# Convolution stage: edge loads prefetched one trip ahead, output-buffer release moved onto the store's own semaphore, and the last mish step carried across trips on the Vector engine

A Trainium2 kernel in raw Bass, reviewed for correctness before it was run.

## The reference

~~~python
import numpy as np
import jax
import jax.numpy as jnp
def _softmax(x, axis=-1):
    return jax.nn.softmax(x, axis=axis)
def _gelu(x):
    return jax.nn.gelu(x, approximate=True)
def _silu(x):
    return jax.nn.silu(x)
def _sigmoid(x):
    return jax.nn.sigmoid(x)
def _layernorm(x, axis=-1, eps=1e-05):
    m = jnp.mean(x, axis=axis, keepdims=True)
    v = jnp.var(x, axis=axis, keepdims=True)
    return (x - m) / jnp.sqrt(v + eps)
def _scatter_add(tgt, idx, src, axis=0):
    return tgt.at[idx].add(src)
def _segment_sum(src, seg, n):
    return jax.ops.segment_sum(src, seg, n)
kernel_name = 'mk_gnn_ffn_d2_gnn_r8_b6f683'
def setup_inputs(seed: int=0):
    np.random.seed(seed)
    _w = jnp.asarray
    def _rec_inputs():
        import jax
        import jax.numpy as jnp
        _gk = jax.random.key(seed)
        x = -0.0003713 + 1 * jax.random.normal(jax.random.fold_in(_gk, 1), (6250, 256), jnp.float32)
        _s = jax.random.randint(jax.random.fold_in(_gk, 2), (50000,), 0, 6250, jnp.int32)
        _d = jax.random.randint(jax.random.fold_in(_gk, 3), (50000,), 0, 6250, jnp.int32)
        _loop = jnp.arange(6250, dtype=jnp.int32)
        src = jnp.concatenate([_s, _d, _loop])
        dst = jnp.concatenate([_d, _s, _loop])
        _o = jnp.argsort(dst, stable=True)
        src = src[_o]
        dst = dst[_o]
        edge_attr_256 = -8.513e-05 + 0.999844 * jax.random.normal(jax.random.fold_in(_gk, 12), (106250, 256), jnp.float32)
        edge_weight = jax.random.uniform(jax.random.fold_in(_gk, 13), (106250,), jnp.float32, 0.0, 1)
        node_vec1 = 0.00268188 + 1.0042 * jax.random.normal(jax.random.fold_in(_gk, 14), (6250, 1), jnp.float32)
        return (x, src, dst, edge_attr_256, edge_weight, node_vec1)
    x, src, dst, edge_attr_256, edge_weight, node_vec1 = _rec_inputs()
    def _L0_gnn_setup():
        import jax, jax.numpy as jnp
        import numpy as np
        N = 6250
        E = 200000
        NFEAT = 256
        NHID = 128
        def _graph_conv(x, W, b, edge_src, edge_dst, edge_weight, num_nodes):
            support = x @ W
            msgs = support[edge_src] * edge_weight[:, None]
            agg = jax.ops.segment_sum(msgs, edge_dst, num_segments=num_nodes)
            return agg + b
        key = jax.random.key(seed)
        ks = jax.random.split(key, 8)
        x = jax.random.normal(ks[0], (N, NFEAT), dtype=jnp.float32)
        edge_src = jax.random.randint(ks[1], (E,), 0, N, dtype=jnp.int32)
        edge_dst = jax.random.randint(ks[2], (E,), 0, N, dtype=jnp.int32)
        edge_weight = jax.random.uniform(ks[3], (E,), dtype=jnp.float32)
        W1 = jax.random.normal(ks[4], (NFEAT, NHID), dtype=jnp.float32) / np.sqrt(NFEAT)
        b1 = jax.random.normal(ks[5], (NHID,), dtype=jnp.float32) * 0.01
        W2 = jax.random.normal(ks[6], (NHID, NFEAT), dtype=jnp.float32) / np.sqrt(NHID)
        b2 = jax.random.normal(ks[7], (NFEAT,), dtype=jnp.float32) * 0.01
        return {'x': x, 'edge_src': edge_src, 'edge_dst': edge_dst, 'edge_weight': edge_weight, 'W1': W1, 'b1': b1, 'W2': W2, 'b2': b2}
    _L0_gnn_all = _L0_gnn_setup()
    _L0_gnn_in = {k: v for k, v in _L0_gnn_all.items() if k in ('W1', 'b1', 'W2', 'b2')}
    del _L0_gnn_all
    def _L0_ffn_setup():
        import jax, jax.numpy as jnp
        import numpy as np
        E, D, H, TOP_K = (6, 256, 256, 2)
        ROUTER_H = D // 2
        key = jax.random.key(seed)
        ks = jax.random.split(key, 12)
        s = 1.0 / np.sqrt(D)
        sh = 1.0 / np.sqrt(H)
        sr = 1.0 / np.sqrt(ROUTER_H)
        return {'features': jax.random.normal(ks[0], (8, 512, D), dtype=jnp.float32), 'router_w1': jax.random.uniform(ks[1], (D, ROUTER_H), jnp.float32, -s, s), 'router_b1': jnp.zeros((ROUTER_H,), jnp.float32), 'router_w2': jax.random.uniform(ks[2], (ROUTER_H, E), jnp.float32, -sr, sr), 'router_b2': jnp.zeros((E,), jnp.float32), 'expert_w1': jax.random.uniform(ks[3], (E, D, H), jnp.float32, -s, s), 'expert_b1': jnp.zeros((E, H), jnp.float32), 'expert_w2': jax.random.uniform(ks[4], (E, H, H), jnp.float32, -sh, sh), 'expert_b2': jnp.zeros((E, H), jnp.float32), 'expert_w3': jax.random.uniform(ks[5], (E, H, D), jnp.float32, -sh, sh), 'expert_b3': jnp.zeros((E, D), jnp.float32)}
    _L0_ffn_all = _L0_ffn_setup()
    _L0_ffn_in = {k: v for k, v in _L0_ffn_all.items() if k in ('router_w1', 'router_b1', 'router_w2', 'router_b2', 'expert_w1', 'expert_b1', 'expert_w2', 'expert_b2', 'expert_w3', 'expert_b3')}
    del _L0_ffn_all
    def _L1_gnn_setup():
        import jax, jax.numpy as jnp
        import numpy as np
        N_NODES, N_EDGES, D = (2500, 40000, 256)
        def mish(x):
            return x * jnp.tanh(jax.nn.softplus(x))
        key = jax.random.key(seed)
        ks = jax.random.split(key, 12)
        s = 1.0 / np.sqrt(D)
        return {'node_features': jax.random.normal(ks[0], (N_NODES, D), jnp.float32), 'edge_features': jax.random.normal(ks[1], (N_EDGES, D), jnp.float32), 'targets': jax.random.normal(ks[2], (N_NODES, 1), jnp.float32), 'src': jax.random.randint(ks[3], (N_EDGES,), 0, N_NODES), 'dst': jax.random.randint(ks[4], (N_EDGES,), 0, N_NODES), 'W_dense': jax.random.uniform(ks[5], (D, D), jnp.float32, -s, s), 'b_dense': jax.random.uniform(ks[6], (D,), jnp.float32, -s, s), 'W_edge': jax.random.uniform(ks[7], (D, D), jnp.float32, -s, s), 'b_edge': jax.random.uniform(ks[8], (D,), jnp.float32, -s, s), 'W_out': jax.random.uniform(ks[9], (D, D), jnp.float32, -s, s), 'b_out': jax.random.uniform(ks[10], (D,), jnp.float32, -s, s)}
    _L1_gnn_all = _L1_gnn_setup()
    _L1_gnn_in = {k: v for k, v in _L1_gnn_all.items() if k in ('W_dense', 'b_dense', 'W_edge', 'b_edge', 'W_out', 'b_out')}
    del _L1_gnn_all
    def _L1_ffn_setup():
        import jax, jax.numpy as jnp
        import numpy as np
        E = 8
        K = 2
        D = 256
        H = 512
        DOUT = 256
        EPS = 1e-05
        key = jax.random.key(seed)
        ks = jax.random.split(key, 9)
        s = 0.02
        return {'x': jax.random.normal(ks[0], (4, 1024, D), jnp.float32), 'gamma': 1.0 + 0.05 * jax.random.normal(ks[1], (D,), jnp.float32), 'beta': 0.05 * jax.random.normal(ks[2], (D,), jnp.float32), 'Wr': 0.01 * jax.random.normal(ks[3], (D, E), jnp.float32), 'br': jnp.zeros((E,), jnp.float32), 'W1': s * jax.random.normal(ks[4], (E, D, H), jnp.float32), 'b1': s * jax.random.normal(ks[5], (E, H), jnp.float32), 'W2': s * jax.random.normal(ks[6], (E, H, DOUT), jnp.float32), 'b2': s * jax.random.normal(ks[7], (E, DOUT), jnp.float32)}
    _L1_ffn_all = _L1_ffn_setup()
    _L1_ffn_in = {k: v for k, v in _L1_ffn_all.items() if k in ('gamma', 'beta', 'Wr', 'br', 'W1', 'b1', 'W2', 'b2')}
    del _L1_ffn_all
    return {'x': x, 'src': src, 'dst': dst, 'edge_attr_256': edge_attr_256, 'edge_weight': edge_weight, 'node_vec1': node_vec1, 'L0_gnn_W1': _L0_gnn_in['W1'], 'L0_gnn_b1': _L0_gnn_in['b1'], 'L0_gnn_W2': _L0_gnn_in['W2'], 'L0_gnn_b2': _L0_gnn_in['b2'], 'L0_ffn_router_w1': _L0_ffn_in['router_w1'], 'L0_ffn_router_b1': _L0_ffn_in['router_b1'], 'L0_ffn_router_w2': _L0_ffn_in['router_w2'], 'L0_ffn_router_b2': _L0_ffn_in['router_b2'], 'L0_ffn_expert_w1': _L0_ffn_in['expert_w1'], 'L0_ffn_expert_b1': _L0_ffn_in['expert_b1'], 'L0_ffn_expert_w2': _L0_ffn_in['expert_w2'], 'L0_ffn_expert_b2': _L0_ffn_in['expert_b2'], 'L0_ffn_expert_w3': _L0_ffn_in['expert_w3'], 'L0_ffn_expert_b3': _L0_ffn_in['expert_b3'], 'L1_gnn_W_dense': _L1_gnn_in['W_dense'], 'L1_gnn_b_dense': _L1_gnn_in['b_dense'], 'L1_gnn_W_edge': _L1_gnn_in['W_edge'], 'L1_gnn_b_edge': _L1_gnn_in['b_edge'], 'L1_gnn_W_out': _L1_gnn_in['W_out'], 'L1_gnn_b_out': _L1_gnn_in['b_out'], 'L1_ffn_gamma': _L1_ffn_in['gamma'], 'L1_ffn_beta': _L1_ffn_in['beta'], 'L1_ffn_Wr': _L1_ffn_in['Wr'], 'L1_ffn_br': _L1_ffn_in['br'], 'L1_ffn_W1': _L1_ffn_in['W1'], 'L1_ffn_b1': _L1_ffn_in['b1'], 'L1_ffn_W2': _L1_ffn_in['W2'], 'L1_ffn_b2': _L1_ffn_in['b2']}
def reference(x, src, dst, edge_attr_256, edge_weight, node_vec1, L0_gnn_W1, L0_gnn_b1, L0_gnn_W2, L0_gnn_b2, L0_ffn_router_w1, L0_ffn_router_b1, L0_ffn_router_w2, L0_ffn_router_b2, L0_ffn_expert_w1, L0_ffn_expert_b1, L0_ffn_expert_w2, L0_ffn_expert_b2, L0_ffn_expert_w3, L0_ffn_expert_b3, L1_gnn_W_dense, L1_gnn_b_dense, L1_gnn_W_edge, L1_gnn_b_edge, L1_gnn_W_out, L1_gnn_b_out, L1_ffn_gamma, L1_ffn_beta, L1_ffn_Wr, L1_ffn_br, L1_ffn_W1, L1_ffn_b1, L1_ffn_W2, L1_ffn_b2):
    import jax
    import jax.numpy as jnp
    def _L0_gnn_ref(x, edge_src, edge_dst, edge_weight, W1, b1, W2, b2):
        import jax, jax.numpy as jnp
        import numpy as np
        N = 6250
        E = 200000
        NFEAT = 256
        NHID = 128
        def _graph_conv(x, W, b, edge_src, edge_dst, edge_weight, num_nodes):
            support = x @ W
            msgs = support[edge_src] * edge_weight[:, None]
            agg = jax.ops.segment_sum(msgs, edge_dst, num_segments=num_nodes)
            return agg + b
        n = x.shape[0]
        h = _graph_conv(x, W1, b1, edge_src, edge_dst, edge_weight, n)
        h = jax.nn.relu(h)
        out = _graph_conv(h, W2, b2, edge_src, edge_dst, edge_weight, n)
        return out
    def _L0_ffn_ref(features, router_w1, router_b1, router_w2, router_b2, expert_w1, expert_b1, expert_w2, expert_b2, expert_w3, expert_b3):
        import jax, jax.numpy as jnp
        import numpy as np
        E, D, H, TOP_K = (6, 256, 256, 2)
        ROUTER_H = D // 2
        rh = jax.nn.relu(features @ router_w1 + router_b1)
        expert_logits = jax.nn.softmax(rh @ router_w2 + router_b2, axis=-1)
        top_w, top_i = jax.lax.top_k(expert_logits, TOP_K)
        routing_weights = jax.nn.softmax(top_w, axis=-1)
        h1 = jax.nn.relu(jnp.einsum('bsd,edh->bseh', features, expert_w1) + expert_b1)
        h2 = jax.nn.relu(jnp.einsum('bseh,ehf->bsef', h1, expert_w2) + expert_b2)
        expert_out = jnp.einsum('bsef,efo->bseo', h2, expert_w3) + expert_b3
        sel = jnp.take_along_axis(expert_out, top_i[:, :, :, None], axis=2)
        combined = jnp.sum(sel * routing_weights[..., None], axis=2)
        return combined
    def _L1_gnn_ref(node_features, edge_features, targets, src, dst, W_dense, b_dense, W_edge, b_edge, W_out, b_out):
        import jax, jax.numpy as jnp
        import numpy as np
        N_NODES, N_EDGES, D = (2500, 40000, 256)
        def mish(x):
            return x * jnp.tanh(jax.nn.softplus(x))
        x = mish(node_features @ W_dense.T + b_dense)
        y = mish(edge_features @ W_edge.T + b_edge)
        msg = jax.nn.relu(x[src] + y)
        agg = jax.ops.segment_sum(msg, dst, num_segments=node_features.shape[0])
        rst = x + agg
        return mish(rst @ W_out.T + b_out)
    def _L1_ffn_ref(x, gamma, beta, Wr, br, W1, b1, W2, b2):
        import jax, jax.numpy as jnp
        import numpy as np
        E = 8
        K = 2
        D = 256
        H = 512
        DOUT = 256
        EPS = 1e-05
        mu = jnp.mean(x, axis=-1, keepdims=True)
        var = jnp.mean(jnp.square(x - mu), axis=-1, keepdims=True)
        xn = (x - mu) * jax.lax.rsqrt(var + EPS) * gamma + beta
        logits = jnp.einsum('bsd,de->bse', xn, Wr) + br
        top_vals, top_idx = jax.lax.top_k(logits, K)
        w = jax.nn.softmax(top_vals, axis=-1)
        w_full = jnp.einsum('bsk,bske->bse', w, jax.nn.one_hot(top_idx, E, dtype=w.dtype))
        y = jnp.zeros(x.shape[:-1] + (DOUT,), x.dtype)
        for e in range(E):
            h = jax.nn.gelu(jnp.einsum('bsd,dh->bsh', xn, W1[e]) + b1[e], approximate=False)
            y_e = jnp.einsum('bsh,hd->bsd', h, W2[e]) + b2[e]
            y = y + y_e * w_full[..., e, None]
        return y
    x = x + _L0_gnn_ref(_layernorm(x, axis=-1), src, dst, edge_weight, L0_gnn_W1, L0_gnn_b1, L0_gnn_W2, L0_gnn_b2)
    x = x + _L0_ffn_ref(_layernorm(x, axis=-1)[None], L0_ffn_router_w1, L0_ffn_router_b1, L0_ffn_router_w2, L0_ffn_router_b2, L0_ffn_expert_w1, L0_ffn_expert_b1, L0_ffn_expert_w2, L0_ffn_expert_b2, L0_ffn_expert_w3, L0_ffn_expert_b3)[0]
    x = x + _L1_gnn_ref(_layernorm(x, axis=-1), edge_attr_256, node_vec1, src, dst, L1_gnn_W_dense, L1_gnn_b_dense, L1_gnn_W_edge, L1_gnn_b_edge, L1_gnn_W_out, L1_gnn_b_out)
    x = x + _L1_ffn_ref(_layernorm(x, axis=-1)[None], L1_ffn_gamma, L1_ffn_beta, L1_ffn_Wr, L1_ffn_br, L1_ffn_W1, L1_ffn_b1, L1_ffn_W2, L1_ffn_b2)[0]
    return x
_drawn_inputs = setup_inputs
def setup_inputs(seed=0):
    import zlib
    import numpy as np
    out = dict(_drawn_inputs(seed))
    spreads = {'L0_ffn_router_b1': (0.0, 0.8),
     'L0_ffn_router_b2': (0.0, 0.8),
     'L0_ffn_expert_b1': (0.0, 0.8),
     'L0_ffn_expert_b2': (0.0, 0.8),
     'L0_ffn_expert_b3': (0.0, 2.0),
     'L1_ffn_br': (0.0, 0.8)}
    factors = {'L0_gnn_b1': 8.0,
     'L0_gnn_b2': 8.0,
     'L0_ffn_router_w1': 6.074,
     'L0_ffn_router_w2': 6.162,
     'L0_ffn_expert_w1': 8.0,
     'L0_ffn_expert_w2': 8.0,
     'L0_ffn_expert_w3': 6.847,
     'L1_gnn_b_dense': 3.591,
     'L1_gnn_b_edge': 4.951,
     'L1_gnn_b_out': 30.902,
     'L1_ffn_gamma': 8.0,
     'L1_ffn_beta': 8.0,
     'L1_ffn_Wr': 8.0,
     'L1_ffn_W1': 8.0,
     'L1_ffn_b1': 64.0,
     'L1_ffn_W2': 8.0,
     'L1_ffn_b2': 187.185}
    for name, (base, spread) in spreads.items():
        noise = np.random.default_rng([zlib.crc32(name.encode()), seed]).standard_normal(out[name].shape)
        drawn = base * np.exp(spread * noise) if base else spread * noise
        out[name] = jnp.asarray(drawn.astype(out[name].dtype))
    for name, factor in factors.items():
        out[name] = (out[name] * factor).astype(out[name].dtype)
    return out
~~~

## The kernel before

This version passed the check below.

Parts that the change does not touch are left out, as marked.

~~~python
import concourse.bass as bass
from concourse import mybir
from contextlib import ExitStack
import numpy as np
FP32 = mybir.dt.float32
BF16 = mybir.dt.bfloat16
I32 = mybir.dt.int32
U32 = mybir.dt.uint32
ALU = mybir.AluOpType
ACT = mybir.ActivationFunctionType
AX = mybir.AxisListType
P = 128
D = 256
KD = D // P
HID = 128
N = 6250
T = 52
NP = T * P
TG = 4
G = T // TG
GN = TG * P
E = 106250
C = 840
CG = 4
EG = C // CG
EGP = EG // 2
SLOTS = 6
IT = EG // SLOTS
MISH = SLOTS // 2
W = 64
TW = NP + W
EPS = 1e-5
# ... lines 33 to 35 left out
HM = H1 // P
ZMAX = 20.0
# ... lines 38 to 44 left out
class Signals:
# ... lines 46 to 49 left out
    def __call__(self, name):
        self.made.append(self.nc.alloc_semaphore(self.prefix + name))
# ... lines 52 to 55 left out
class Chip:
    def __init__(self, nc, ctx, io):
        self.nc, self.io = nc, io
        sb = lambda name, shape, dt=FP32: ctx.enter_context(nc.sbuf_tensor(name, shape, dt))
# ... lines 60 to 62 left out
        self.dstrel = sb("dstrel", [P, C])
        self.weight = sb("weight_sb", [P, C])
        self.base = sb("base_row", [1, EG], I32)
        self.window = sb("window_row", [1, EG], I32)
        self.passes = sb("passes", [1, 1], I32)
        self.iota = sb("iota_sb", [P, W])
        self.ident = sb("ident_sb", [P, P])
        self.mv = sb("mv", [P, T, 2])
# ... lines 71 to 73 left out
        dram = lambda name, shape, dt=FP32: nc.dram_tensor(name, shape, dt, kind="Internal").ap()
        self.t1 = dram("support_table", (NP, HID))
        self.t2 = dram("hidden_table", (NP, HID))
        self.t3 = dram("node_table", (NP, D))
        self.mish_d = dram("edge_mish_table", (EG, P, CG, D))
        self.base_d = dram("base_dram", (EG,))
        self.span_d = dram("span_dram", (EG,))
def stage_setup(nc, c):
    io = c.io
    with ExitStack() as ctx:
        sb = lambda name, shape, dt=FP32: ctx.enter_context(nc.sbuf_tensor(name, shape, dt))
# ... lines 85 to 102 left out
        def _(sp):
            sp.dma_start(dst_g[:], io["dst_g"]).then_inc(dst_in, 16)
            sp.dma_start(dst_t[:], io["dst_t"]).then_inc(edges_in, 16)
            sp.dma_start(c.src[:], io["src_t"]).then_inc(x_in, 16)
            sp.dma_start(c.weight[:], io["weight_t"]).then_inc(x_in, 16)
            sp.dma_start(c.iota[:], io["iota"]).then_inc(x_in, 16)
            sp.dma_start(c.ident[:], io["ident"]).then_inc(x_in, 16)
            sp.dma_start(c.x[:], io["x"].rearrange("(t p) d -> p t d", p=P)).then_inc(x_in, 16)
# ... lines 111 to 120 left out
        def _(dve):
# ... lines 122 to 130 left out
            dve.wait_ge(spans_in, 48)
            by_chunk = lambda a, j: a[:].rearrange("p (g j) -> p j g", j=CG)[:, j, :]
            for j in range(CG):
                nc.vector.tensor_tensor(by_chunk(c.dstrel, j), by_chunk(dst_tf, j), base_bc[:], ALU.subtract)
# ... lines 135 to 140 left out
def stage_stats(nc, c, name):
    with ExitStack() as ctx:
        stats = ctx.enter_context(nc.sbuf_tensor(f"{name}_stats", [P, TG, 6], FP32))
        mv4 = ctx.enter_context(nc.sbuf_tensor(f"{name}_mv4", [P, TG, 2], FP32))
        dev = ctx.enter_context(nc.sbuf_tensor(f"{name}_dev", [P, T], FP32))
# ... lines 146 to 152 left out
        def _(dve):
            with dve.Fori(0, G) as g:
                for s in range(TG):
                    nc.vector.bn_stats(stats[:, s, :], c.x[:, bass.ds(g * TG + s, 1), :].rearrange("p a d -> p (a d)")).then_inc(stats_done, 1)
                take(dve, stats_done, TG)
                for s in range(TG):
                    nc.vector.bn_aggr(mv4[:, s, :], stats[:, s, :]).then_inc(mv_done, 1)
                take(dve, mv_done, TG)
                link(dve, nc.vector.tensor_copy(c.mv[:, bass.ds(g * TG, TG), :], mv4[:]), mv_done)
            dve.sem_inc(all_done, 1)
            dve.wait_ge(dev_done, 1)
            link(dve, nc.vector.reciprocal(c.rstd[:], dev[:]), mv_done)
            link(dve, nc.vector.tensor_tensor(dev[:], c.rstd[:], c.rstd[:], ALU.mult), mv_done)
            link(dve, nc.vector.scalar_tensor_tensor(dev[:], c.mv[:, :, 1], EPS, dev[:], ALU.add, ALU.mult), mv_done)
            link(dve, nc.vector.tensor_scalar(dev[:], dev[:], -0.5, 1.5, ALU.mult, ALU.add), mv_done)
            nc.vector.tensor_tensor(c.rstd[:], c.rstd[:], dev[:], ALU.mult)
        @block.scalar
        def _(act):
            act.wait_ge(all_done, 1)
            act.activation(dev[:], c.mv[:, :, 1], ACT.Sqrt, bias=c.eps[:]).then_inc(dev_done, 1)
def tokens(a, g, h):
    return a[..., bass.ds(g * GN + h * (GN // 2), GN // 2)]
def normalise(dve, nc, c, xn, g, h, xn_ready):
    for s in range(2):
        tile = bass.ds(g * TG + 2 * h + s, 1)
        last = nc.vector.tensor_scalar(xn[:, s, :], c.x[:, tile, :].rearrange("p a d -> p (a d)"),
                                       c.mv[:, tile, 0], c.rstd[:, tile], ALU.subtract, ALU.mult)
    last.then_inc(xn_ready, 1)
def transpose_half(nc, c, out, xn):
# ... lines 182 to 185 left out
def store_rows(sp, table, g, h, rows, rows_ready, rows_out, rows_free):
    take(sp, rows_ready[h])
    sp.dma_start(table[bass.ds(g * GN + h * (GN // 2), GN // 2), :].rearrange("(s p) d -> p s d", p=P),
                 rows[h][:]).then_inc(rows_out[h], 16)
def stage_support(nc, c):
    io = c.io
    with ExitStack() as ctx:
        sb = lambda name, shape, dt=FP32: ctx.enter_context(nc.sbuf_tensor(name, shape, dt))
        pb = lambda name, shape: ctx.enter_context(nc.psum_tensor(name, shape, FP32))
        sem = ctx.enter_context(Signals(nc))
        sem2 = lambda name: [sem(f"{name}{h}") for h in range(2)]
        w1 = sb("gw1", [P, KD, HID])
        xn = [sb(f"s_xn{h}", [P, 2, D]) for h in range(2)]
# ... lines 199 to 231 left out
                    take(act, pt_ready[h])
                    act.copy(xt[h][:], ps_t[h][:]).then_inc(xt_ready[h], 1)
        @block.tensor
        def _(pe):
            pe.wait_ge(w_in, 16)
            with pe.Fori(0, G) as g:
                for h in range(2):
                    take(pe, xn_ready[h])
                    transpose_half(nc, c, ps_t[h], xn[h]).then_inc(pt_ready[h], 1)
                for h in range(2):
                    take(pe, xt_ready[h])
                    for s in range(2):
                        for k in range(KD):
                            last = pe.matmul(ps_y[h][:, s, :], xt[h][:, k, s * P:(s + 1) * P], w1[:, k, :],
                                             start=k == 0, stop=k == KD - 1)
                    last.then_inc(py_ready[h], 1)
def stage_conv(nc, c, part, table):
    io, name = c.io, f"conv{part}"
    with ExitStack() as ctx:
        sb = lambda n, shape, dt=FP32: ctx.enter_context(nc.sbuf_tensor(f"{name}_{n}", shape, dt))
        pb = lambda n, shape: ctx.enter_context(nc.psum_tensor(f"{name}_{n}", shape, FP32))
        sem = ctx.enter_context(Signals(nc, name + "_"))
        idx = sb("idx", [P, 2, SLOTS // 2 * CG], I32)
        rel = sb("rel", [P, C])
        window = sb("window", [1, EG], I32)
        gath = [sb(f"gath{s}", [P, CG, HID]) for s in range(SLOTS)]
        hot = [sb(f"hot{s}", [P, CG, W]) for s in range(SLOTS)]
        we = sb("we", [P, KD, D])
        bias, parts, ones = bias_buffers(sb)
        ln2 = sb("ln2", [P, 1])
        edge = [sb(f"edge{r}", [P, KD, CG * P]) for r in range(MISH)]
        q = [sb(f"q{r}", [P, CG, D]) for r in range(MISH)]
        neg = [sb(f"neg{r}", [P, CG, D]) for r in range(MISH)]
        ps = [pb(f"ps{n}", [P, W]) for n in range(2)]
        ps_z = [pb(f"pz{r}", [P, CG, D]) for r in range(MISH)]
        sums = c.feat[:, 0, :]
        gathered = [nc.alloc_semaphore(f"{name}_gathered{s}") for s in range(SLOTS)]
        slot_free = [sem(f"slot_free{s}") for s in range(SLOTS)]
        hot_ready = [sem(f"hot_ready{s}") for s in range(SLOTS)]
        ps_ready = [sem(f"ps_ready{n}") for n in range(2)]
        ps_free = [sem(f"ps_free{n}") for n in range(2)]
        idx_ready, own, act_own, neg_own = sem("idx_ready"), sem("own"), sem("act_own"), sem("neg_own")
        w_in, parts_ready = sem("w_in"), sem("parts_ready")
        per_r = lambda n: [sem(f"{n}{r}") for r in range(MISH)]
        edge_in, edge_free, z_done, z_free = per_r("edge_in"), per_r("edge_free"), per_r("z_done"), per_r("z_free")
        z_ready, q_ready, neg_ready, neg_out, neg_free = (per_r("z_ready"), per_r("q_ready"), per_r("neg_ready"),
                                                          per_r("neg_out"), per_r("neg_free"))
        block = ctx.enter_context(nc.Block())
        def load_passes(eng):
            return eng.value_load(c.passes[0:1, 0:1], min_val=1, max_val=TW // W)
        @block.sync
        def _(sp):
            sp.dma_start(we[:], io["l_we"]).then_inc(w_in, 16)
            sp.dma_start(bias[0][:], io["l_be"]).then_inc(w_in, 16)
            for r in range(MISH):
                sp.sem_inc(edge_free[r], 1)
            with sp.Fori(0, load_passes(sp)) as k:
                with sp.Fori(0, IT) as i:
                    group = lambda r: bass.ds(i * MISH + (part * IT * MISH + r), 1)
                    for r in range(MISH):
                        take(sp, edge_free[r])
                        sp.dma_start(edge[r][:], io["edge_t"][group(r)].rearrange("a p k e -> p (a k) e")).then_inc(edge_in[r], 16)
                    for r in range(MISH):
                        take(sp, neg_ready[r])
                        sp.dma_start(c.mish_d[group(r)].rearrange("a p j d -> p (a j) d"), neg[r][:]).then_inc(neg_out[r], 16)
                    for r in range(MISH):
                        take(sp, neg_out[r], 16)
                        sp.sem_inc(neg_free[r], 1)
        @block.gpsimd
        def _(pool):
            for s in range(SLOTS):
                pool.sem_inc(slot_free[s], 1)
            with pool.Fori(0, load_passes(pool)) as k:
                with pool.Fori(0, IT) as i:
                    for half in range(2):
                        for s in range(half * 3, half * 3 + 3):
                            take(pool, slot_free[s])
                        nc.gpsimd.tensor_copy(idx[:, half, :], c.src[:, bass.ds(i * (SLOTS * CG) + half * (SLOTS // 2 * CG), SLOTS // 2 * CG)]).then_inc(idx_ready, 1)
                        take(pool, idx_ready)
                        for s in range(half * 3, half * 3 + 3):
                            for j in range(CG):
                                col = (s - half * 3) * CG + j
                                pool.indirect_dma_start(
                                    gath[s][:, j, :], None, table[:, :],
                                    bass.IndirectOffsetOnAxis(ap=idx[:, half, col:col + 1], axis=0),
                                ).then_inc(gathered[s], 16)
        @block.vector
        def _(dve):
            def mish_begin(r):
                take(dve, z_done[r])
                dve.sem_inc(edge_free[r], 1)
                nc.vector.tensor_scalar(q[r][:], ps_z[r][:], ZMAX, None, ALU.min).then_inc(z_ready[r], 1)
            def mish_end(r):
                take(dve, q_ready[r])
                take(dve, neg_free[r])
                link(dve, nc.vector.scalar_tensor_tensor(neg[r][:], q[r][:], -1.0, ps_z[r][:], ALU.add, ALU.mult), neg_own)
                dve.sem_inc(z_free[r], 1)
                dve.sem_inc(neg_ready[r], 1)
            def add(i, s):
                at = dve.value_load(window[0:1, bass.ds(i * SLOTS + s, 1)], min_val=0, max_val=NP)
                take(dve, ps_ready[s % 2])
                here = sums[:, bass.ds(at, W)]
                link(dve, nc.vector.tensor_tensor(here, here, ps[s % 2][:], ALU.add), own)
                dve.sem_inc(ps_free[s % 2], 1)
                dve.sem_inc(slot_free[s], 1)
            for n in range(2):
                dve.sem_inc(ps_free[n], 1)
            for r in range(MISH):
                dve.sem_inc(z_free[r], 1)
                dve.sem_inc(neg_free[r], 1)
            nc.vector.memset(ln2[:], LN2)
            nc.vector.memset(ones[:], 1.0)
            nc.vector.memset(sums, 0.0)
            nc.vector.tensor_copy(rel[:], c.dstrel[:])
            link(dve, nc.vector.tensor_copy(window[:], c.base[:]), own)
            dve.wait_ge(w_in, 32)
            split_bias(dve, nc, c, bias, parts, own)
            dve.sem_inc(parts_ready, 2)
            with dve.Fori(0, load_passes(dve)) as k:
                with dve.Fori(0, IT) as i:
                    for s in range(SLOTS):
                        for j in range(CG):
                            col = bass.ds(i * (SLOTS * CG) + s * CG + j, 1)
                            last = nc.vector.tensor_scalar(hot[s][:, j, :], c.iota[:], rel[:, col], c.weight[:, col],
                                                           ALU.is_equal, ALU.mult)
                        last.then_inc(hot_ready[s], 1)
                    for r in range(MISH):
                        add(i, 2 * r)
                        add(i, 2 * r + 1)
                        mish_begin(r)
                        if r:
                            mish_end(r - 1)
                    mish_end(MISH - 1)
                nc.vector.tensor_scalar(rel[:], rel[:], -float(W), None, ALU.add)
                link(dve, nc.vector.tensor_scalar(window[:], window[:], float(W), float(NP), ALU.add, ALU.min), own)
        @block.scalar
        def _(act):
            act.wait_ge(parts_ready, 1)
            log_exp_table(act)
            with act.Fori(0, load_passes(act)) as k:
                with act.Fori(0, IT) as i:
                    for r in range(MISH):
                        take(act, z_ready[r])
                        mish_factor(act, q[r][:], ln2, act_own, q_ready[r])
        @block.tensor
        def _(pe):
            def segment(k, i, s):
                take(pe, hot_ready[s])
                take(pe, ps_free[s % 2])
                pe.wait_ge(gathered[s], k * (IT * CG * 16) + i * (CG * 16) + CG * 16)
                for j in range(CG):
                    last = pe.matmul(ps[s % 2][:], gath[s][:, j, :], hot[s][:, j, :], start=j == 0, stop=j == CG - 1)
                last.then_inc(ps_ready[s % 2], 1)
            def product(r):
                take(pe, edge_in[r], 16)
                take(pe, z_free[r])
                for j in range(CG):
                    for m in range(KD):
                        pe.matmul(ps_z[r][:, j, :], edge[r][:, m, j * P:(j + 1) * P], we[:, m, :], start=m == 0, stop=False)
                    last = pe.matmul(ps_z[r][:, j, :], ones[:], parts[:], start=False, stop=True)
                last.then_inc(z_done[r], 1)
            pe.wait_ge(parts_ready, 1)
            with pe.Fori(0, load_passes(pe)) as k:
                with pe.Fori(0, IT) as i:
                    for r in range(MISH):
                        segment(k, i, 2 * r)
                        segment(k, i, 2 * r + 1)
                        product(r)
def stage_hidden(nc, c):
    io = c.io
    with ExitStack() as ctx:
        sb = lambda name, shape, dt=FP32: ctx.enter_context(nc.sbuf_tensor(name, shape, dt))
        sem = ctx.enter_context(Signals(nc))
        sem2 = lambda name: [sem(f"{name}{h}") for h in range(2)]
        b1 = sb("gb1", [P, 1])
        hid = [sb(f"h_hid{h}", [P, 2 * P]) for h in range(2)]
        rows = [sb(f"h_rows{h}", [P, 2, HID]) for h in range(2)]
        ps = [ctx.enter_context(nc.psum_tensor(f"h_ps{h}", [P, 2, HID], FP32)) for h in range(2)]
# ... lines 410 to 450 left out
def stage_convolved(nc, c):
    io = c.io
    with ExitStack() as ctx:
        sb = lambda name, shape, dt=FP32: ctx.enter_context(nc.sbuf_tensor(name, shape, dt))
        sem = ctx.enter_context(Signals(nc))
        sem2 = lambda name: [sem(f"{name}{h}") for h in range(2)]
        w2, b2 = sb("gw2", [P, D]), sb("gb2", [P, D])
        sums = [sb(f"c_sums{h}", [P, 2 * P]) for h in range(2)]
        ps = [ctx.enter_context(nc.psum_tensor(f"c_ps{h}", [P, 2, D], FP32)) for h in range(2)]
# ... lines 460 to 476 left out
        def _(pe):
            pe.wait_ge(w_in, 32)
            with pe.Fori(0, G) as g:
                for h in range(2):
                    take(pe, sums_ready[h])
                    for s in range(2):
                        last = pe.matmul(ps[h][:, s, :], sums[h][:, s * P:(s + 1) * P], w2[:], start=True, stop=True)
                    last.then_inc(ps_ready[h], 1)
        @block.vector
        def _(dve):
            dve.wait_ge(w_in, 32)
            with dve.Fori(0, G) as g:
                for h in range(2):
                    x = c.x[:, bass.ds(g * TG + 2 * h, 2), :]
                    link(dve, nc.vector.tensor_tensor(x, x, b2[:].unsqueeze(1).to_broadcast([P, 2, D]), ALU.add), own)
                    take(dve, ps_ready[h])
                    link(dve, nc.vector.tensor_tensor(x, x, ps[h][:], ALU.add), own)
                    dve.sem_inc(ps_free[h], 1)
def stage_route(nc, c, mix):
    io, name = c.io, f"r{mix}"
    experts = (E0, E1)[mix]
    with ExitStack() as ctx:
        sb = lambda n, shape, dt=FP32: ctx.enter_context(nc.sbuf_tensor(f"{name}_{n}", shape, dt))
        pb = lambda n, shape: ctx.enter_context(nc.psum_tensor(f"{name}_{n}", shape, FP32))
        sem = ctx.enter_context(Signals(nc, name + "_"))
        sem2 = lambda n: [sem(f"{n}{h}") for h in range(2)]
        if mix == 0:
            w1, b1 = sb("w1", [P, KD, P]), sb("b1", [P, 1])
# ... lines 505 to 539 left out
        def _(dve):
            nc.vector.memset(logit[:], -1e30)
            dve.wait_ge(w_in, 16 * len(loads))
            with dve.Fori(0, G) as g:
                for h in range(2):
                    normalise(dve, nc, c, xn[h], g, h, xn_ready[h])
                for h in range(2):
                    take(dve, pl_ready[h])
                    link(dve, nc.vector.tensor_tensor(logit[:, bass.ds(g * TG + 2 * h, 2), 0:experts], ps_l[h][:, :, 0:experts],
                                                      b2[:].unsqueeze(1).to_broadcast([P, 2, experts]), ALU.add), own)
            if mix == 0:
                some = logit[:, :, 0:experts]
                wide = lambda ap: ap.unsqueeze(2).to_broadcast([P, T, experts])
                link(dve, nc.vector.tensor_reduce(top[:], some, AX.X, ALU.max), own)
                nc.vector.tensor_tensor(some, some, wide(top[:]), ALU.subtract).then_inc(shifted_ready, 1)
                take(dve, exp_ready)
                link(dve, nc.vector.tensor_reduce(total[:], some, AX.X, ALU.add), own)
                link(dve, nc.vector.reciprocal(total[:], total[:]), own)
                link(dve, nc.vector.tensor_tensor(some, some, wide(total[:]), ALU.mult), own)
            for t in range(T):
                last = nc.vector.max(best[:, t, :], logit[:, t, :])
# ... lines 561 to 569 left out
            link(dve, nc.vector.reciprocal(w_0[:], total[:]), own)
            link(dve, nc.vector.tensor_tensor(w_1[:], second[:], w_0[:], ALU.mult), own)
            every = iota8[:].unsqueeze(1).to_broadcast([P, T, 8])
            for n, w_n in enumerate((w_0, w_1)):
                link(dve, nc.vector.tensor_tensor(mask[:], every, over(at[:, :, n]), ALU.is_equal), own)
                out = (c.route, mask)[n]
                link(dve, nc.vector.tensor_tensor(out[:], mask[:], over(w_n[:]), ALU.mult), own)
            nc.vector.tensor_tensor(c.route[:], c.route[:], mask[:], ALU.add)
        @block.scalar
# ... lines 579 to 607 left out
        def _(pe):
            pe.wait_ge(w_in, 16 * len(loads))
            with pe.Fori(0, G) as g:
# ... lines 611 to 613 left out
                if mix == 0:
# ... lines 615 to 620 left out
                    for h in range(2):
                        take(pe, hid_ready[h])
                        for s in range(2):
                            last = pe.matmul(ps_l[h][:, s, 0:E0], hid[h][:, s * P:(s + 1) * P], w2[:], start=True, stop=True)
                        last.then_inc(pl_ready[h], 1)
                else:
# ... lines 627 to 640 left out
def stage_last_bias(nc, c, mix):
    io, name = c.io, f"lb{mix}"
    experts = (E0, E1)[mix]
    with ExitStack() as ctx:
        sb = lambda n, shape, dt=FP32: ctx.enter_context(nc.sbuf_tensor(f"{name}_{n}", shape, dt))
        sem = ctx.enter_context(Signals(nc, name + "_"))
        sem2 = lambda n: [sem(f"{n}{h}") for h in range(2)]
        bias = sb("bias", [experts, D])
        route = [sb(f"route{h}", [P, 2, 8]) for h in range(2)]
        rt = [sb(f"rt{h}", [8, 2 * P]) for h in range(2)]
        ps_r = [ctx.enter_context(nc.psum_tensor(f"{name}_pr{h}", [8, 2 * P], FP32)) for h in range(2)]
        ps_y = [ctx.enter_context(nc.psum_tensor(f"{name}_py{h}", [P, 2, D], FP32)) for h in range(2)]
# ... lines 653 to 659 left out
        def _(dve):
            with dve.Fori(0, G) as g:
                for h in range(2):
                    nc.vector.tensor_copy(route[h][:], c.route[:, bass.ds(g * TG + 2 * h, 2), :]).then_inc(route_ready[h], 1)
                for h in range(2):
                    x = c.x[:, bass.ds(g * TG + 2 * h, 2), :]
                    take(dve, py_ready[h])
                    nc.vector.tensor_tensor(x, x, ps_y[h][:], ALU.add)
# ... lines 668 to 674 left out
        def _(pe):
            pe.wait_ge(b_in, 16)
            with pe.Fori(0, G) as g:
# ... lines 678 to 682 left out
                for h in range(2):
                    take(pe, rt_ready[h])
                    for s in range(2):
                        last = pe.matmul(ps_y[h][:, s, :], rt[h][0:experts, s * P:(s + 1) * P], bias[:], start=True, stop=True)
                    last.then_inc(py_ready[h], 1)
def stage_experts0(nc, c):
    io = c.io
    with ExitStack() as ctx:
        sb = lambda n, shape, dt=FP32: ctx.enter_context(nc.sbuf_tensor(f"e0_{n}", shape, dt))
# ... lines 692 to 696 left out
        ps_1 = [ctx.enter_context(nc.psum_tensor(f"e0_p1_{m}", [P, GN], FP32)) for m in range(KD)]
        ps_2 = [ctx.enter_context(nc.psum_tensor(f"e0_p2_{m}", [P, GN], FP32)) for m in range(KD)]
        ps_3 = ctx.enter_context(nc.psum_tensor("e0_p3", [P, TG, D], FP32))
# ... lines 700 to 712 left out
        def _(pe):
            def first(g, e):
                for m in range(KD):
                    for k in range(KD):
                        last = pe.matmul(ps_1[m][:], w[0][e][:, k, m * P:(m + 1) * P], c.feat[:, k, bass.ds(g * GN, GN)],
                                         start=k == 0, stop=k == KD - 1)
                    last.then_inc(p1_ready, 1)
# ... lines 720 to 734 left out
            with pe.Fori(0, G) as g:
                first(g, 0)
                for e in range(E0):
                    take(pe, h1_ready, KD)
                    if e + 1 < E0:
                        first(g, e + 1)
                    if e > 0:
                        take(pe, h2_ready, KD)
# ... lines 743 to 756 left out
        def _(dve):
            def add(g, e):
                take(dve, p3_ready)
                for s in range(TG):
                    tile = bass.ds(g * TG + s, 1)
                    x = c.x[:, tile, :].rearrange("p a d -> p (a d)")
                    last = nc.vector.scalar_tensor_tensor(x, ps_3[:, s, :], c.route[:, tile, e], x, ALU.mult, ALU.add)
                link(dve, last, own)
                dve.sem_inc(p3_free, 1)
# ... lines 766 to 776 left out
def stage_experts1(nc, c):
    io = c.io
    with ExitStack() as ctx:
        sb = lambda n, shape, dt=FP32: ctx.enter_context(nc.sbuf_tensor(f"e1_{n}", shape, dt))
# ... lines 781 to 785 left out
        ps_1 = [ctx.enter_context(nc.psum_tensor(f"e1_p1_{m}", [P, GN], FP32)) for m in range(HM)]
        ps_2 = [ctx.enter_context(nc.psum_tensor(f"e1_p2_{n}", [P, TG, D], FP32)) for n in range(2)]
# ... lines 788 to 800 left out
        def _(pe):
            for e in range(E1):
                pe.wait_ge(w_in[e], 32)
            with pe.Fori(0, G) as g:
                for e in range(E1):
                    for m in range(HM):
                        for k in range(KD):
                            last = pe.matmul(ps_1[m][:], w1[e][:, k, m * P:(m + 1) * P], c.feat[:, k, bass.ds(g * GN, GN)],
                                             start=k == 0, stop=k == KD - 1)
                        last.then_inc(p1_ready[m], 1)
# ... lines 811 to 827 left out
        def _(dve):
            dve.sem_inc(p2_free, 2)
            with dve.Fori(0, G) as g:
                for e in range(E1):
                    take(dve, p2_ready)
                    for s in range(TG):
                        tile = bass.ds(g * TG + s, 1)
                        x = c.x[:, tile, :].rearrange("p a d -> p (a d)")
                        last = nc.vector.scalar_tensor_tensor(x, ps_2[e % 2][:, s, :], c.route[:, tile, e], x, ALU.mult, ALU.add)
                    link(dve, last, own)
                    dve.sem_inc(p2_free, 1)
def split_bias(dve, nc, c, bias, parts, own):
    b, high, rest, total = bias
    link(dve, nc.vector.tensor_copy(high[:], b[:]), own)
    link(dve, nc.vector.tensor_scalar(total[:], high[:], c.ident[0:3, 0:1], None, ALU.mult), own)
    link(dve, nc.vector.tensor_tensor(rest[:], b[:], high[:], ALU.subtract), own)
    for row in (1, 2):
        link(dve, nc.vector.tensor_copy(high[:], rest[:]), own)
        link(dve, nc.vector.scalar_tensor_tensor(total[:], high[:], c.ident[0:3, row:row + 1], total[:], ALU.mult, ALU.add), own)
        link(dve, nc.vector.tensor_tensor(rest[:], rest[:], high[:], ALU.subtract), own)
    link(dve, nc.vector.tensor_copy(parts[:], total[:]), own)
# ... lines 849 to 858 left out
def stage_node_mish(nc, c):
    io = c.io
    with ExitStack() as ctx:
        sb = lambda n, shape, dt=FP32: ctx.enter_context(nc.sbuf_tensor(f"n_{n}", shape, dt))
        pb = lambda n, shape: ctx.enter_context(nc.psum_tensor(f"n_{n}", shape, FP32))
        sem = ctx.enter_context(Signals(nc, "n_"))
        sem2 = lambda n: [sem(f"{n}{h}") for h in range(2)]
        wd = sb("wd", [P, KD, D])
        bias, parts, ones = bias_buffers(sb)
# ... lines 868 to 876 left out
        xn_ready, pt_ready, xt_ready, py_ready = sem2("xn_ready"), sem2("pt_ready"), sem2("xt_ready"), sem2("py_ready")
        z_ready, q_ready, rows_ready, rows_pe = sem2("z_ready"), sem2("q_ready"), sem2("rows_ready"), sem2("rows_pe")
        pu_ready, pu_free, rows_out, rows_free = sem2("pu_ready"), sem2("pu_free"), sem2("rows_out"), sem2("rows_free")
        block = ctx.enter_context(nc.Block())
# ... lines 881 to 891 left out
        def _(dve):
# ... lines 893 to 899 left out
            with dve.Fori(0, G) as g:
                for h in range(2):
                    normalise(dve, nc, c, xn[h], g, h, xn_ready[h])
                for h in range(2):
                    take(dve, py_ready[h])
                    nc.vector.tensor_scalar(q[h][:], ps_y[h][:], ZMAX, None, ALU.min).then_inc(z_ready[h], 1)
                for h in range(2):
                    take(dve, q_ready[h])
                    link(dve, nc.vector.tensor_scalar(q[h][:], q[h][:], -1.0, 1.0, ALU.mult, ALU.add), own)
                    take(dve, rows_free[h])
                    link(dve, nc.vector.tensor_tensor(rows[h][:], q[h][:], ps_y[h][:], ALU.mult), own)
                    dve.sem_inc(rows_ready[h], 1)
                    dve.sem_inc(rows_pe[h], 1)
# ... lines 913 to 915 left out
        def _(act):
            act.wait_ge(parts_ready, 1)
            log_exp_table(act)
            with act.Fori(0, G) as g:
# ... lines 920 to 922 left out
                for h in range(2):
                    take(act, z_ready[h])
                    mish_factor(act, q[h][:], ln2, act_own, q_ready[h])
        @block.tensor
        def _(pe):
            pe.wait_ge(parts_ready, 1)
            with pe.Fori(0, G) as g:
# ... lines 930 to 932 left out
                for h in range(2):
                    take(pe, xt_ready[h])
                    for s in range(2):
                        for k in range(KD):
                            pe.matmul(ps_y[h][:, s, :], xt[h][:, k, s * P:(s + 1) * P], wd[:, k, :], start=k == 0, stop=False)
                        last = pe.matmul(ps_y[h][:, s, :], ones[:], parts[:], start=False, stop=True)
                    last.then_inc(py_ready[h], 1)
                for h in range(2):
                    take(pe, rows_pe[h])
                    transpose_half(nc, c, ps_u[h], rows[h]).then_inc(pu_ready[h], 1)
def stage_edges(nc, c):
    RING = 3
    with ExitStack() as ctx:
        sb = lambda n, shape, dt=FP32: ctx.enter_context(nc.sbuf_tensor(f"x_{n}", shape, dt))
        pb = lambda n, shape: ctx.enter_context(nc.psum_tensor(f"x_{n}", shape, FP32))
        sem = ctx.enter_context(Signals(nc, "x_"))
        idx = sb("idx", [P, 2, SLOTS // 2 * CG], I32)
        rel = sb("rel", [P, C])
        window = sb("window", [1, EG], I32)
        neg = [sb(f"neg{n}", [P, CG, D]) for n in range(RING)]
        node = [sb(f"node{s}", [P, CG, D]) for s in range(SLOTS)]
        hot = [sb(f"hot{n}", [P, CG, W]) for n in range(RING)]
        ps_a = [pb(f"pa{n}", [P, KD, W]) for n in range(RING)]
        own, add_own, idx_ready = sem("own"), sem("add_own"), sem("idx_ready")
        neg_in = [sem(f"neg_in{n}") for n in range(RING)]
        neg_free = [sem(f"neg_free{n}") for n in range(RING)]
        msg_ready, sum_ready = sem("msg_ready"), sem("sum_ready")
        gathered = [nc.alloc_semaphore(f"x_gathered{s}") for s in range(SLOTS)]
        node_free = [sem(f"node_free{s}") for s in range(SLOTS)]
        block = ctx.enter_context(nc.Block())
        def load_passes(eng):
            return eng.value_load(c.passes[0:1, 0:1], min_val=1, max_val=TW // W)
        @block.sync
        def _(sp):
            for n in range(RING):
                sp.sem_inc(neg_free[n], 1)
            with sp.Fori(0, load_passes(sp)) as k:
                with sp.Fori(0, IT) as i:
                    for s in range(SLOTS):
                        take(sp, neg_free[s % RING])
                        sp.dma_start(neg[s % RING][:], c.mish_d[bass.ds(i * SLOTS + s, 1)].rearrange("a p j d -> p (a j) d")
                                     ).then_inc(neg_in[s % RING], 16)
        @block.gpsimd
        def _(pool):
            for s in range(SLOTS):
                pool.sem_inc(node_free[s], 1)
            with pool.Fori(0, load_passes(pool)) as k:
                with pool.Fori(0, IT) as i:
                    for half in range(2):
                        for s in range(half * 3, half * 3 + 3):
                            take(pool, node_free[s])
                        nc.gpsimd.tensor_copy(idx[:, half, :], c.src[:, bass.ds(i * (SLOTS * CG) + half * (SLOTS // 2 * CG), SLOTS // 2 * CG)]).then_inc(idx_ready, 1)
                        take(pool, idx_ready)
                        for s in range(half * 3, half * 3 + 3):
                            for j in range(CG):
                                col = (s - half * 3) * CG + j
                                pool.indirect_dma_start(
                                    node[s][:, j, :], None, c.t3[:, :],
                                    bass.IndirectOffsetOnAxis(ap=idx[:, half, col:col + 1], axis=0),
                                ).then_inc(gathered[s], 16)
        @block.tensor
        def _(pe):
            with pe.Fori(0, load_passes(pe)) as k:
                with pe.Fori(0, IT) as i:
                    for s in range(SLOTS):
                        n = s % RING
# ... lines 999 to 1012 left out
        def _(dve):
            def message(k, i, s):
# ... lines 1015 to 1017 left out
                take(dve, neg_in[s % RING], 16)
                dve.wait_ge(gathered[s], k * (IT * CG * 16) + i * (CG * 16) + CG * 16)
                nc.vector.tensor_tensor(node[s][:], node[s][:], neg[s % RING][:], ALU.subtract).then_inc(own, 1)
            def add(i, s):
                at = dve.value_load(window[0:1, bass.ds(i * SLOTS + s, 1)], min_val=0, max_val=NP)
# ... lines 1023 to 1041 left out
def stage_node_out(nc, c):
    io = c.io
    with ExitStack() as ctx:
        sb = lambda n, shape, dt=FP32: ctx.enter_context(nc.sbuf_tensor(f"o_{n}", shape, dt))
# ... lines 1046 to 1052 left out
        ps_y = [ctx.enter_context(nc.psum_tensor(f"o_py{h}", [P, 2, D], FP32)) for h in range(2)]
# ... lines 1054 to 1088 left out
        def _(dve):
# ... lines 1090 to 1094 left out
            with dve.Fori(0, G) as g:
                for h in range(2):
                    take(dve, py_ready[h])
                    nc.vector.tensor_scalar(q[h][:], ps_y[h][:], ZMAX, None, ALU.min).then_inc(z_ready[h], 1)
                for h in range(2):
                    x = c.x[:, bass.ds(g * TG + 2 * h, 2), :]
# ... lines 1101 to 1104 left out
def build(nc, io, out):
    with ExitStack() as ctx:
# ... lines 1107 to 1127 left out
        with nc.semaphore("stored") as stored, nc.Block() as block:
# ... lines 1129 to 1133 left out
def kernel(**inp):
# ... lines 1135 to 1185 left out
    io = {k: nc.dram_tensor("in_" + k, v.shape, mybir.dt.from_np(v.dtype), kind="ExternalInput").ap() for k, v in arrays.items()}
    out = nc.dram_tensor("out", (N, D), FP32, kind="ExternalOutput").ap()
# ... lines 1188 to 1191 left out
~~~

## The change

The convolution stage also computes the edge mish table, and this change removes a drain at the end of each trip. The Sync engine now loads the next trip's edge block before storing the current trip's result, and within a trip it no longer waits for stores itself. The Vector engine waits on the store's completion semaphore directly, seeded with 16 so that the first use passes. The third mish finish of a trip moves behind the first mish start of the next trip, with trip 0 peeled off and a final finish after the loop.

~~~diff
--- before.py
+++ after.py
@@ -273,31 +273,36 @@
         idx_ready, own, act_own, neg_own = sem("idx_ready"), sem("own"), sem("act_own"), sem("neg_own")
         w_in, parts_ready = sem("w_in"), sem("parts_ready")
         per_r = lambda n: [sem(f"{n}{r}") for r in range(MISH)]
         edge_in, edge_free, z_done, z_free = per_r("edge_in"), per_r("edge_free"), per_r("z_done"), per_r("z_free")
-        z_ready, q_ready, neg_ready, neg_out, neg_free = (per_r("z_ready"), per_r("q_ready"), per_r("neg_ready"),
-                                                          per_r("neg_out"), per_r("neg_free"))
+        z_ready, q_ready, neg_ready, neg_out = per_r("z_ready"), per_r("q_ready"), per_r("neg_ready"), per_r("neg_out")
         block = ctx.enter_context(nc.Block())
         def load_passes(eng):
             return eng.value_load(c.passes[0:1, 0:1], min_val=1, max_val=TW // W)
         @block.sync
         def _(sp):
+            group = lambda i, r: bass.ds(i * MISH + (part * IT * MISH + r), 1)
+            def load(i, r):
+                take(sp, edge_free[r])
+                sp.dma_start(edge[r][:], io["edge_t"][group(i, r)].rearrange("a p k e -> p (a k) e")).then_inc(edge_in[r], 16)
+            def store(i, r):
+                take(sp, neg_ready[r])
+                sp.dma_start(c.mish_d[group(i, r)].rearrange("a p j d -> p (a j) d"), neg[r][:]).then_inc(neg_out[r], 16)
             sp.dma_start(we[:], io["l_we"]).then_inc(w_in, 16)
             sp.dma_start(bias[0][:], io["l_be"]).then_inc(w_in, 16)
             for r in range(MISH):
                 sp.sem_inc(edge_free[r], 1)
             with sp.Fori(0, load_passes(sp)) as k:
-                with sp.Fori(0, IT) as i:
-                    group = lambda r: bass.ds(i * MISH + (part * IT * MISH + r), 1)
+                for r in range(MISH):
+                    load(0, r)
+                with sp.Fori(0, IT - 1) as i:
                     for r in range(MISH):
-                        take(sp, edge_free[r])
-                        sp.dma_start(edge[r][:], io["edge_t"][group(r)].rearrange("a p k e -> p (a k) e")).then_inc(edge_in[r], 16)
-                    for r in range(MISH):
-                        take(sp, neg_ready[r])
-                        sp.dma_start(c.mish_d[group(r)].rearrange("a p j d -> p (a j) d"), neg[r][:]).then_inc(neg_out[r], 16)
-                    for r in range(MISH):
-                        take(sp, neg_out[r], 16)
-                        sp.sem_inc(neg_free[r], 1)
+                        load(i + 1, r)
+                        store(i, r)
+                for r in range(MISH):
+                    store(IT - 1, r)
+            for r in range(MISH):
+                sp.wait_ge(neg_out[r], 16)
         @block.gpsimd
         def _(pool):
             for s in range(SLOTS):
                 pool.sem_inc(slot_free[s], 1)
@@ -322,9 +327,9 @@
                 dve.sem_inc(edge_free[r], 1)
                 nc.vector.tensor_scalar(q[r][:], ps_z[r][:], ZMAX, None, ALU.min).then_inc(z_ready[r], 1)
             def mish_end(r):
                 take(dve, q_ready[r])
-                take(dve, neg_free[r])
+                take(dve, neg_out[r], 16)
                 link(dve, nc.vector.scalar_tensor_tensor(neg[r][:], q[r][:], -1.0, ps_z[r][:], ALU.add, ALU.mult), neg_own)
                 dve.sem_inc(z_free[r], 1)
                 dve.sem_inc(neg_ready[r], 1)
             def add(i, s):
@@ -333,13 +338,26 @@
                 here = sums[:, bass.ds(at, W)]
                 link(dve, nc.vector.tensor_tensor(here, here, ps[s % 2][:], ALU.add), own)
                 dve.sem_inc(ps_free[s % 2], 1)
                 dve.sem_inc(slot_free[s], 1)
+            def step(i, first):
+                for s in range(SLOTS):
+                    for j in range(CG):
+                        col = bass.ds(i * (SLOTS * CG) + s * CG + j, 1)
+                        last = nc.vector.tensor_scalar(hot[s][:, j, :], c.iota[:], rel[:, col], c.weight[:, col],
+                                                       ALU.is_equal, ALU.mult)
+                    last.then_inc(hot_ready[s], 1)
+                for r in range(MISH):
+                    add(i, 2 * r)
+                    add(i, 2 * r + 1)
+                    mish_begin(r)
+                    if r or not first:
+                        mish_end((r - 1) % MISH)
             for n in range(2):
                 dve.sem_inc(ps_free[n], 1)
             for r in range(MISH):
                 dve.sem_inc(z_free[r], 1)
-                dve.sem_inc(neg_free[r], 1)
+                dve.sem_inc(neg_out[r], 16)
             nc.vector.memset(ln2[:], LN2)
             nc.vector.memset(ones[:], 1.0)
             nc.vector.memset(sums, 0.0)
             nc.vector.tensor_copy(rel[:], c.dstrel[:])
@@ -347,22 +365,12 @@
             dve.wait_ge(w_in, 32)
             split_bias(dve, nc, c, bias, parts, own)
             dve.sem_inc(parts_ready, 2)
             with dve.Fori(0, load_passes(dve)) as k:
-                with dve.Fori(0, IT) as i:
-                    for s in range(SLOTS):
-                        for j in range(CG):
-                            col = bass.ds(i * (SLOTS * CG) + s * CG + j, 1)
-                            last = nc.vector.tensor_scalar(hot[s][:, j, :], c.iota[:], rel[:, col], c.weight[:, col],
-                                                           ALU.is_equal, ALU.mult)
-                        last.then_inc(hot_ready[s], 1)
-                    for r in range(MISH):
-                        add(i, 2 * r)
-                        add(i, 2 * r + 1)
-                        mish_begin(r)
-                        if r:
-                            mish_end(r - 1)
-                    mish_end(MISH - 1)
+                step(0, True)
+                with dve.Fori(1, IT) as i:
+                    step(i, False)
+                mish_end(MISH - 1)
                 nc.vector.tensor_scalar(rel[:], rel[:], -float(W), None, ALU.add)
                 link(dve, nc.vector.tensor_scalar(window[:], window[:], float(W), float(NP), ALU.add, ALU.min), own)
         @block.scalar
         def _(act):
~~~

## The check

The check is the build for the chip, then a run in the instruction-level simulator with its race detector on. The run must end, and the outputs must be finite and agree with the reference within bounds. The ways it can end:

A. it passes
B. a data race: two accesses to the same memory (SBUF, PSUM or DRAM) that nothing orders, a PSUM bank conflict among them
C. a semaphore race: a wait that different increments can meet, or an increment or clear that is not ordered with a wait and can change what the wait sees
D. deadlock or hang: instructions wait on each other for ever, whether the build finds the cycle, the simulator stops, or the run times out
E. NaN or inf turns up in an output or on the way
F. wrong values: finite, but they differ from the reference by more than the check allows
G. a read of memory that was never written or still holds another tile's data, or an access out of bounds
H. the build refuses the kernel: no space, an operand or instruction that the hardware rules do not allow, or a check of the builder such as low-precision accumulation
I. the chip stops the program with an error

## The review, before the run

Constants: C = 840, EG = 210, IT = 35, MISH = 3. The omitted helpers are read from their use: `take` waits and then subtracts, and `link` increments and then takes.

**`neg_out[r]`, the riskiest place.** It now has two kinds of increment (`dve.sem_inc(neg_out[r], 16)` and the store's 16) and two waiters (Vector `take(dve, neg_out[r], 16)`, Sync `sp.wait_ge(neg_out[r], 16)`).
- Per r, the seed is 16 and each pass adds 35·16 and takes 35·16, so it ends at 16.
- Trip 0 takes the seed, leaving 0. Only then does Vector raise `neg_ready[r]`, and only then does Sync issue the store.
- The value therefore never exceeds 16, and 16 means the whole store has landed. This meets the Trainium skill's rule in "DMA: Bandwidth & Descriptors" that the semaphore be 0 at first DMA use and that only the full increment counts.
- The seed cannot meet Sync's final wait. That wait follows `store(IT - 1, r)`, which follows `neg_ready[r]`, which follows Vector's last subtraction.
- Ordered increments from two sources already appear on `edge_free` (seeded by Sync, refilled by Vector).
- Every store is seen complete before the block ends, so `mish_d` is safe to read later and a semaphore clear at stage exit is ordered.

**Deadlock.** Sync's order is load(0,0..2), then per i load(i+1,r), store(i,r), then three stores.
- load(i+1,r) needs `mish_begin(r)` of trip i, whose block is already loaded.
- store(i,0) and store(i,1) need `mish_end` after `mish_begin(1)` and `mish_begin(2)` of the same trip, also already loaded.
- store(i,2) needs `mish_end(2)`, which now comes after `mish_begin(0)` of trip i+1. That needs load(i+1,0), issued earlier in the same Sync trip.
- The product for r=0 in trip i+1 needs `z_free[0]` from trip i, already given. The product for r=2 waits on the carried `mish_end(2)`, which depends on nothing later in TensorE's queue.
- At the pass end, `mish_end(MISH - 1)` precedes store(34,2). The next pass peels trip 0 again, so nothing is finished twice.

**Counts per pass, per r.** `edge_free`, `edge_in`, `z_done`, `z_free`, `z_ready`, `q_ready` and `neg_ready` each get 35 increments and 35 takes. Sync loads 3 + 34·3 and stores 34·3 + 3. ScalarE and TensorE loops are unchanged and match.

**Buffers in flight.**
- `edge[r]` is overwritten only after `z_done[r]`, so TensorE has finished reading.
- `q[r]` is rewritten only after its own `mish_end`, which is linked; the carried step uses q[2] while q[0] is restarted.
- `neg[r]` is rewritten only after its store is seen complete.
- `mish_d` rows rewritten in a later pass are ordered through `neg_out`, then `neg_ready`.
- `hot[s]` for trip i+1 is written after `add(i, s)` took `ps_ready`.
- `rel` and `window` are updated after the last step; the linked window write precedes the next value loads.

**PSUM.** Each `ps_z[r]` is 4 KiB, two banks. With two `ps` banks this fills all eight. The carried `mish_end(2)` reads `ps_z[2]` while TensorE may write `ps` or `ps_z[1]`; these are other banks. TensorE's next write to `ps_z[2]` waits on `z_free[2]`.

**Indices.** `group(i + 1, r)` peaks at 34·3 + 105 + 2 = 209 of 210. `Fori(1, IT)` gives columns up to 839 and window entries up to 209. The peeled trip covers columns 0 to 23 and windows 0 to 5.

**Build.** Constant `bass.ds` starts, `(i + 1) * MISH` and a loop starting at 1 are new forms in this stage but ordinary. No `neg_free` reference remains in this stage. SBUF and PSUM sizes are unchanged. Six more value loads on Vector add some register use.

**Numerics.** Operations and operands are unchanged; only the order of independent work moves.

Least trust: `neg_out`, mixing engine seeding with DMA increments and two waiters.

Chances: A 88%, B 2%, C 4%, D 2%, E 0.5%, F 1%, G 0.5%, H 1.5%, I 0.5%.

Forecast: A.

## The result

The version passed the check.

## Why

`C // CG` gives EG = 210 groups, so IT = 35 trips per pass and MISH = 3 buffers. The body of `take` is left out above. Its uses fit a wait followed by a subtraction, and the counts below rest on that.

**The store semaphore.** `dve.sem_inc(neg_out[r], 16)` seeds 16, and the first `take(dve, neg_out[r], 16)` for each r brings it to 0. Only after that does `dve.sem_inc(neg_ready[r], 1)` let Sync issue the store, so one store per r is in flight at most.
- Each pass adds 35·16 and takes 35·16, so the value is 16 again once the last store of the pass has landed.
- Once the seed is taken, a value of 16 therefore means the whole store has landed, as the Trainium skill's "DMA: Bandwidth & Descriptors" requires. `neg[r]` is overwritten only then.
- Without the seed, Vector would stop at that take, which stands before the `neg_ready` increment that the first store waits for. Neither could move (not run).

**The carried finish and the load order.** In Vector's order, the finish of buffer 2, which is `mish_end((r - 1) % MISH)` at r = 0, now stands after `mish_begin(0)` of the next trip. That start needs the next trip's block 0. In Sync's order, `load(i + 1, r)` with r = 0 stands ahead of `store(i, r)` with r = 2, so the block arrives without that store.
- The prefetch is thus a condition of the carry, not only a gain in speed. With all three stores placed ahead of the next loads, Sync would wait at store 2 for a finish that stands behind a start needing Sync's later load 0 (not run).
- `z_free[0]` was given in the earlier trip, so `product(0)` does not wait on the carried finish.

**The edges of the pass.** `if r or not first` leaves out the finish at r = 0 in trip 0, and `mish_end(MISH - 1)` follows the loop. Finishes of r = 2 number 34 + 1 = 35, against 35 starts. A finish there in the first pass would have waited for a `q_ready[2]` that nobody had raised (not run). Sync loads 3 + 34·3 = 105 blocks and stores 34·3 + 3 = 105. The highest group in part 1 is 34·3 + 105 + 2 = 209, the last row of `mish_d`.

**Buffers.** After the first load of each `edge[r]`, which Sync's own seed lets through, `load` writes `edge[r]` only after `mish_begin(r)` took `z_done[r]`, when TensorE has finished reading it. `q[2]` and `ps_z[2]` live one start longer. Their next contents come from `mish_begin(2)` and `product(2)` of the next trip, which follow the carried finish in Vector's order and through `z_free[2]`.

**The end of the block.** `sp.wait_ge(neg_out[r], 16)` follows the last `store`, whose `neg_ready` follows Vector's last subtraction, so the seed cannot satisfy it. Without that wait, the last stores could still be reading `neg[r]` when the stage frees it (not run).

**PSUM.** Each `ps_z[r]` takes 4·256·4 = 4096 bytes per partition, two banks' worth. The old code ran the last finish before writing the next trip's `hot`, so TensorE could not yet start that trip. Now TensorE can write `ps` and `ps_z[1]` while Vector reads `ps_z[2]`. This is safe only if these lie in different banks. No line above gives the placement, and the passing run is consistent with it.

The evidence is one passing run with the race detector on. It does not settle whether the change saves time, and no run with a part left out is shown.

## On a chip

The Trainium skill's "PSUM — Partial Sum Buffer" says that two engines in one bank and quadrant at once raise an error on the chip. The new overlap of `mish_end(2)` with TensorE's next-trip matmuls depends on bank placement that the code above does not show. Nothing shown tells what a chip run does with it, or how the gather, load and store timings fall there.

## The review in hindsight

The forecast was right. The deciding step was following Sync and Vector in code order: `store(i,2)` needs the carried `mish_end(2)`, which needs `mish_begin(0)` of the next trip, which needs `load(i+1,0)`, "issued earlier in the same Sync trip". That closes the most likely hang. The second was showing that `neg_out` "never exceeds 16", which lets one semaphore serve as both seed and store completion.

One step was stated more firmly than the code allows. "With two `ps` banks this fills all eight" assumes that each `ps[n]` has its own bank and that each `ps_z[r]` starts on a bank boundary. The sizes leave room for this, but no line shown fixes the addresses. The review named the new read of `ps_z[2]` beside TensorE's writes, but did not say that the old loop kept TensorE out of the next trip until that finish was done. That makes this overlap one the earlier pass had not tested.

## What to carry to other kernels

When the tail of a loop trip is carried into the next trip on one engine, write out every other engine's order and check that what the next trip's head needs is issued before anything that waits for the carried tail. When a Sync store's completion semaphore also takes a seed and each wait takes 16, it is enough to show that the seed is consumed before the first DMA can be issued and that only one DMA is in flight on it. Count the peeled trip and the finish after the loop against the starts. List which PSUM accesses newly overlap, because an earlier pass did not exercise those.
